# A change to a kernel

A Trainium2 kernel in raw Bass. Each change is traced through the code before it is run; then its result is given, and at the end why.

## The inputs

The reference program's inputs, by name, type and shape:

~~~text
x: float32 [12500, 96]
src: int32 [412500]
dst: int32 [412500]
edge_attr_4: float32 [412500, 4]
edge_weight1: float32 [412500, 1]
L0_gnn_W_l0: float32 [1, 96]
L0_gnn_b_l0: float32 [96]
L0_gnn_W_l1: float32 [96, 96]
L0_gnn_b_l1: float32 [96]
L0_gnn_W00: float32 [96, 96]
L0_gnn_b00: float32 [96]
L0_gnn_W01: float32 [96, 96]
L0_gnn_b01: float32 [96]
L0_gnn_W10: float32 [96, 96]
L0_gnn_b10: float32 [96]
L0_gnn_W11: float32 [96, 96]
L0_gnn_b11: float32 [96]
L1_gnn_W_node: float32 [96, 96]
L1_gnn_b_node: float32 [96]
L1_gnn_g_node: float32 [96]
L1_gnn_beta_node: float32 [96]
L1_gnn_W_edge: float32 [4, 96]
L1_gnn_b_edge: float32 [96]
L1_gnn_g_edge: float32 [96]
L1_gnn_beta_edge: float32 [96]
L1_gnn_W_msg: float32 [288, 96]
L1_gnn_b_msg: float32 [96]
L1_gnn_g_msg: float32 [96]
L1_gnn_beta_msg: float32 [96]
~~~

## The kernel

This version passes the check below. Parts that the changes do not touch are left out, as marked.

~~~python
from contextlib import ExitStack
import concourse.bass as bass
from concourse import mybir
F32 = mybir.dt.float32
BF16 = mybir.dt.bfloat16
I32 = mybir.dt.int32
U8 = mybir.dt.uint8
ALU = mybir.AluOpType
ACT = mybir.ActivationFunctionType
AX_X = mybir.AxisListType.X
P = 128
T = 26
W = 112
R = 32
CH = 4
CHUNKS = [(t, min(CH, T - t)) for t in range(0, T, CH)]
NC_ = len(CHUNKS)
V = 4
U = 2
LEAD = 2
EARLY = 2
NB = 4
Q = V * NC_
QH = U * NC_
NODE_TILES = 2
UN = 10
EPS = 1e-5
def slabs_of(edges):
    return -(-edges // (T * P * V)) * V
def inner_steps(n, npad, slabs):
    halves, step = slabs // U, NODE_TILES * P
    steps = min((n * (halves - 1) // halves - P) // step, npad // step, halves - 1)
# ... lines 33 to 43 stand in the diff
    first, last = GROUPS[g]
    return CHUNKS[first][0], sum(CHUNKS[last])
def pool_tiles(tiles, j, g):
    by_hand = [t for slab, t, _ in HAND[:tiles] if slab == j]
    return [t for t in range(*group_tiles(g)) if t not in by_hand]
def need(eng, sem, count):
    if not isinstance(count, int) or count > 0:
        eng.wait_ge(sem, count)
def opening(k):
    return isinstance(k, int) and k == 0
def repeat(eng, n, body):
    body(0)
    if n > 1:
        with eng.Fori(1, n) as k:
            body(k)
def phases(eng, iters, start, body):
    body(0, 0)
    for lo, hi, late in ((1, start, 0), (start, min(start + 1, iters), 1), (start + 1, iters, 2)):
        if lo < hi:
            with eng.Fori(lo, hi) as k:
                body(k, late)
class Marks:
    def __init__(self, sem, *names):
        self.sem, self.names = sem, names
    def of(self, ins):
        ins.then_inc(self.sem, 1)
    def wait(self, eng, name, i):
        eng.wait_ge(self.sem, len(self.names) * i + self.names.index(name) + 1)
def staged(eng, iters, width, plan, ahead=None, start=None, side=()):
    parts = V // U
    half = width // parts
    def beside(k, late, q):
        h, at = q // half, q % half
        for place, stage in side:
            if late > 0 and place == at:
                stage((k - start) * parts + h)
            if (late > 1 or (late and h)) and place == at + half:
                stage((k - start) * parts + h - 1)
    def body(k, late):
        if ahead:
            ahead(k)
        for q in range(width):
            beside(k, late, q)
            for lag, stage in plan:
                if q >= lag:
                    stage(k, q - lag)
                elif not opening(k):
                    stage(k - 1, q - lag + width)
    phases(eng, iters, iters if start is None else start, body)
    for place, stage in side:
        if place >= half and start < iters:
            stage((iters - start) * parts - 1)
    for q in range(max(lag for lag, _ in plan)):
        for lag, stage in plan:
            if q < lag:
                stage(iters - 1, width + q - lag)
def chunk(q):
    t0, nt = CHUNKS[q % NC_]
    return q // NC_, q % NC_, t0, nt
def gnn_kernel(nc, a, out):
    NPAD, C = a["x_rows"].shape
    N = a["nodes"]
    E = a["edges"]
    S = slabs_of(E)
    ITERS = S // V
    STEP = NODE_TILES * P
    STEPS = NPAD // STEP
    TILES = NPAD // P
    EPAD = S * T * P
    C1 = C + 1
    D = a["ea_nat"].shape[0]
# ... lines 115 to 118 left out
    PAIRS = V // U
# ... lines 120 to 123 left out
    with ctx:
# ... lines 125 to 142 left out
        rel = sb("rel", [P, S * T])
# ... lines 144 to 148 left out
        hand_i = [sb(f"hand_i{h}", [1, P], I32) for h in range(len(HAND))]
# ... lines 150 to 182 left out
        hand_at = nc.dram_tensor("hand_at", (len(HAND), ITERS * P), I32, kind="Internal").ap()
# ... lines 184 to 188 left out
        near = nc.dram_tensor("near", (S, T * P), BF16, kind="Internal").ap()
        early_idx = [sb(f"early_idx{j}", [P, T], I32) for j in range(V)]
        early_got = [sb(f"early_got{j}", [P, T * C]) for j in range(EARLY)]
        next_pass = {p: {f"idx{j}": nc.alloc_semaphore(f"{p}_idx{j}") for j in range(V)} for p in ("last", "conv1")}
        early = {n: nc.alloc_semaphore(f"early_{n}") for j in range(EARLY) for n in (f"got{j}{g}" for g in range(len(GROUPS)))}
        early["handin"] = nc.alloc_semaphore("early_handin")
        early |= {n: nc.alloc_semaphore(f"early_{n}") for n in ("const", "cols", "nearout", *(f"idx{j}" for j in range(V)))}
# ... lines 196 to 223 left out
        class Preparation:
            def __init__(self, where):
                self.dst_i = sb("dst_i", [P, S * T], I32, where)
                self.dst_n = sb("dst_n", [S, T * P], I32, where)
                self.near_f = sb("near_f", [S, T * P], F32, where)
                self.inside = sb("inside", [P, T * P], BF16, where)
# ... lines 230 to 236 left out
                self.near_b = sb("near_b", [S, T * P], BF16, where)
                self.hand_n = [sb(f"hand_n{h}", [ITERS, P], I32, where) for h in range(len(HAND))]
            def gathers(self, gp, s):
                for j in range(EARLY):
                    gp.wait_ge(early[f"idx{j}"], 16)
                    for g in range(len(GROUPS)):
                        for t in range(*group_tiles(g)):
                            gather(gp, a["x_rows"], early_got[j], early_idx[j], t, early[f"got{j}{g}"])
            def loads(self, sp, s):
                dst_i, dst_n, heads, heads_s, due = self.dst_i, self.dst_n, self.heads, self.heads_s, self.due
                for j in range(V):
# ... lines 248 to 257 left out
            def load_hand_nodes(self, sp):
                for n, (slab, t, _) in zip(self.hand_n, HAND):
                    src = a["src_t"].rearrange("(k v) p t -> k v p t", v=V)[:, slab, :, t:t + 1]
                    sp.dma_start(n[:].rearrange("k (p i) -> k p i", i=1), src, allow_slow_non_contiguous=True).then_inc(early["handin"], 16)
            def hand_places(self, v, sem):
                v.wait_ge(early["handin"], 16 * len(HAND))
# ... lines 264 to 278 left out
            def windows(self, v, s, base_bank, count_bank):
# ... lines 280 to 303 left out
                rel3 = rel[:].rearrange("p (s t) -> p s t", t=T)
                go(v.tensor_tensor(rel3, rel3, base_bank.unsqueeze(2).to_broadcast([P, S, T]), ALU.subtract))
                done()
                def count(at, x, bound):
                    go(v.tensor_scalar(inside[0:x.shape[0], 0:x.shape[1]], x, bound, 0.0, ALU.is_ge, ALU.add,
# ... lines 309 to 327 left out
                go(v.tensor_scalar(tmp[0:1, 2:3], tmp[0:1, 4:5], tmp[0:1, 6:7], float(2 * E), ALU.add, ALU.is_equal))
# ... lines 329 to 335 left out
        def edge_pass(name, table, y=None, split_edges=False, stats=False, last=False):
# ... lines 337 to 339 left out
            HANDS = HAND_OF[name]
# ... lines 341 to 343 left out
            with ExitStack() as st:
# ... lines 345 to 359 left out
                got = early_got + [sb(f"{name}_got{j}", [P, T * C + SPARE], F32, st) for j in range(EARLY, V)]
                AT = 64 if stats else 0
                row = [sb(f"{name}_row{r}", [AT + K, T * P], BF16, st) for r in range(U)]
# ... lines 363 to 367 left out
                dst = sb(f"{name}_dst", [P, T], F32, st)
                off = sb(f"{name}_off", [P, CH], F32, st)
                if last:
# ... lines 371 to 378 left out
                    q_idx = sb(f"{name}_q_idx", [P, T], I32, st)
# ... lines 380 to 396 left out
                if not last:
                    z = sb(f"{name}_z", [C1, STEP], F32, st)
                    END = STEPS - inner_steps(N, NPAD, S)
                    assert END % 2 == 0 and 2 * STEP <= 512
                    def end_part(at, n, parts=P):
                        return [got[V - 1 - w][0:parts, at:at + n] for w in range(END // 2)]
                    z_end, rows_end = end_part(0, 2 * STEP, C1), end_part(2 * STEP, 2 * WIDE)
                    if stats:
                        at = 2 * STEP + 2 * WIDE
                        xs_end, nf_end, sq_end = (end_part(at + i * WIDE, WIDE) for i in range(3))
                        at += 3 * WIDE
                        mv_end, parts_end = end_part(at, 2 * TW), end_part(at + 2 * TW, 6 * TW)
                        rstd_end, shift_end = end_part(at + 8 * TW, TW), end_part(at + 9 * TW, TW)
                if split_edges:
                    cols = sb("cols", [C, STEP], F32, st)
                    rows_out = sb("h1_out", [P, NODE_TILES * C], F32, st)
                ps = pools(st, hid=1, pre=2, win=2, own=1, **(dict(feat=1, node=1) if stats else dict(f=1, tot=1) if last else dict(node=1, e=1)))
                if split_edges:
                    pieces = -(-COLS // 512)
                    wide = -(-COLS // pieces)
                    cuts = [(x[:, 0:min(wide, COLS - c * wide)], slice(c * wide, min((c + 1) * wide, COLS)))
                            for c, x in enumerate([*ps["hid"], *ps["pre"], *ps["win"], *ps["node"], *ps["own"]][:pieces])]
                    assert len(cuts) == pieces and D * PIECE <= 512
                if split_edges:
                    base_bank, count_bank = ps["e"][0][:, 0:S], ps["e"][0][:, S:S + 4]
                iota = ps["own"][0][:, CH * C:CH * C + P]
                squares = ps["own"][0][:, 0:CH * C]
                turned = [x[:, 512 - W:512] for x in ps["win"]]
                s = Sems(st, name)
                s.update(early if split_edges else next_pass[name])
                following = None if last else next_pass["conv1" if split_edges else "last"]
                block = st.enter_context(nc.Block())
                NEAR = 3
                def left(k, q):
                    return Q * k + q - 1
                def turn(k, j):
                    return PAIRS * k + j // U
                def load_rows(sp, r, slab):
                    src, n = (ea_parts, 3 * D + 1) if last else (w_parts, 4)
                    at = bass.ds(slab * (T * P), T * P)
                    for i in range(3):
                        sp.dma_start(row[r][AT + i * n:AT + (i + 1) * n, :], src[:, at]).then_inc(s[f"row{r}"], 16)
                    if last:
                        sp.dma_start(row[r][KE:KE + 1, :], near[bass.ds(slab, 1), :]).then_inc(s[f"row{r}"], 16)
                    if stats:
                        for i in range(3):
                            n = 3 * D + 1
                            sp.dma_start(srow[r][i * n:(i + 1) * n, :], ea_parts[:, at]).then_inc(s[f"srow{r}"], 16)
                ROWS = 16 * (4 if last else 3)
                def load_idx(sp, j, slab):
                    load_slab_idx(sp, idx[j], slab, s[f"idx{j}"])
                def load_hand(sp, h, k):
                    sp.dma_start(hand_i[h][:], hand_at[h:h + 1, bass.ds(k * P, P)]).then_inc(s[f"hand_idx{h}"], 16)
                def store_hand_places(sp):
                    sp.wait_ge(s["hand_made"], len(HAND))
                    for h, n in enumerate(prep.hand_n):
                        sp.dma_start(hand_at[h:h + 1, :].rearrange("o (k p) -> (o k) p", p=P), n[:]).then_inc(s["hand_kept"], 16)
                    for x in (h1_all, p_all):
                        sp.dma_start(x[NPAD:NPAD + 1, :], ones[0:1, 0:C]).then_inc(s["hand_kept"], 16)
                    sp.wait_ge(s["hand_kept"], 16 * (len(HAND) + 2))
                def fetch_rows(sp, k, j, final):
                    for (slab, t, _), h, lo, hi in hand_rows(HANDS, j):
                        sp.wait_ge(s[f"hand_idx{h}"], 16 * (k + 1))
                        sp.nop(nofuse=True)
                        if not opening(k):
                            sp.wait_ge(s["add"], Q * (k - 1) + NC_ * slab + t // CH + 1)
                        sp.nop(nofuse=True)
                        to = got[slab][:].bitcast(U8)
                        for at in range(lo, hi, BATCH):
                            end = min(at + BATCH, hi)
                            _, places = nc.values_load_multi_w_load_instructions(
                                hand_i[h][0:1, at:end], engines=(mybir.EngineType.SP,), min_val=0, max_val=4 * C * (NPAD - 1),
                                skip_runtime_bounds_check_because="src names rows of the table, and the padding its last one")
# ... lines 470 to 476 stand in the diff
                        act.wait_ge(s["hand_kept"], 16 * (len(HAND) + 2))
                    act.dma_start(hand_act[:, ACT_FROM:P], hand_at[ACT_TILE:ACT_TILE + 1, bass.ds(k * P + ACT_FROM, P - ACT_FROM)]
                                  ).then_inc(s["act_idx"], 16)
                places_act = [None]
                def act_rows(act, k, q):
                    if HANDS <= ACT_TILE:
                        return
                    slab, t, _ = HAND[ACT_TILE]
                    if q == 0:
                        load_act_places(act, k)
                    if q not in ACT_CHUNKS:
                        return
                    n = (q - ACT_CHUNKS[0]) * ACT_ROWS
                    at = ACT_FROM + n
                    if n == 0:
                        act.wait_ge(s["act_idx"], 16 * (k + 1))
                        act.nop(nofuse=True)
                        if not opening(k):
                            act.wait_ge(s["add"], Q * (k - 1) + NC_ * slab + t // CH + 1)
                            act.nop(nofuse=True)
                    if n % ACT_LOADS == 0:
                        _, places_act[0] = nc.values_load_multi_w_load_instructions(
                            hand_act[0:1, at:at + ACT_LOADS], engines=(mybir.EngineType.Activation,), min_val=0, max_val=4 * C * (NPAD - 1),
                            skip_runtime_bounds_check_because="src names rows of the table, and the padding its last one")
                    to = got[slab][:].bitcast(U8)
                    for p in range(at, at + ACT_ROWS):
                        place = places_act[0][(p - ACT_FROM) % ACT_LOADS]
                        act.dma_start(to[p:p + 1, 4 * t * C:4 * t * C + ROW_B],
                                      bytes_of[bass.ds(place, ROW_B)].unsqueeze(0)).then_inc(s[f"hand{ACT_TILE}"], 16)
                w_hid = w_hid1 if last else w_hid0_at if stats else w_hid0
                def hidden(pe, r, q, n):
                    t0, nt = CHUNKS[q % NC_]
                    need(pe, s["rhid"], n)
                    if last:
                        need(pe, s["hot_t"], n)
                    pe.matmul(ps["hid"][0][0:HC, 0:nt * P], w_hid[:], row[r][AT:AT + K, t0 * P:(t0 + nt) * P],
                              start=True, stop=True).then_inc(s["hid"], 1)
                def features(pe, r, q, b, n, free):
                    t0, nt = CHUNKS[q % NC_]
                    need(pe, s["rf"], n)
                    pe.matmul(ps["feat"][0][0:C, 0:nt * P], w_hid1[0:KE, 0:C], srow[r][:, t0 * P:(t0 + nt) * P],
                              start=True, stop=True).then_inc(s["f"], 1)
                def relu_hidden(act, q, b, n, free):
                    nt = CHUNKS[q % NC_][1]
                    act.wait_ge(s["hid"], n + 1)
                    need(act, s["pre"], free)
                    act.activation(hid[b][0:C, 0:nt * P], ps["hid"][0][0:C, 0:nt * P], ACT.Relu).then_inc(s["rhid"], 1)
                def relu_features(act, q, b, n, free):
                    nt = CHUNKS[q % NC_][1]
                    act.wait_ge(s["f"], n + 1)
                    need(act, s["bn"], free)
                    act.activation(feat[b][:, 0:nt * P], ps["feat"][0][0:C, 0:nt * P], ACT.Relu).then_inc(s["rf"], 1)
                def tiles_of(x, nt, stride):
                    return x[:, 0:nt * stride].rearrange("p (t c) -> p t c", c=stride)[:, :, 0:C]
                def part_of(q, i, nt):
                    at = part[q % NB][:, i * CH * C1:i * CH * C1 + nt * C1]
                    return at.rearrange("p (t c) -> p t c", c=C1)
                def relu_message(act, q, b, n, free, part_free):
                    nt = CHUNKS[q % NC_][1]
                    m3 = tiles_of(ps["pre"][b], nt, C)
                    act.wait_ge(s["add"], n + 1)
                    if last:
                        need(act, s["sq"], free)
                        act.activation(tiles_of(msg[b], nt, C), m3, ACT.Relu).then_inc(s["msg"], 1)
                    need(act, s["seg"], part_free)
                    act.activation(part_of(q, 0, nt)[:, :, 0:C], m3, ACT.Relu).then_inc(s["part0"], 1)
                def subtract_first(v, q, b, n):
                    nt = CHUNKS[q % NC_][1]
                    v.wait_ge(s["part0"], n + 1)
                    m3 = tiles_of(ps["pre"][b], nt, C)
                    v.scalar_tensor_tensor(out=m3, in0=m3, scalar=0.0, in1=part_of(q, 0, nt)[:, :, 0:C],
# ... lines 548 to 571 left out
                def batch_statistics(v, slab, q, b, n):
# ... lines 573 to 578 left out
                    if c == NC_ - 1:
                        v.wait_ge(s["bn"], n + 1)
                        need(v, s["keep"], slab)
                        v.nop(nofuse=True)
# ... lines 583 to 585 left out
                def add_gathered(v, j, q, b, n):
# ... lines 587 to 589 left out
                    v.tensor_tensor(at, at, got[j][:, t0 * C:(t0 + nt) * C], ALU.add).then_inc(s["add"], 1)
                def add_squares(v, q, b, n):
# ... lines 592 to 594 left out
                    v.tensor_tensor(squares[:, 0:nt * C], squares[:, 0:nt * C], sq[b][:, 0:nt * C], ALU.add).then_inc(s["sumsq"], 1)
                def prepare(v):
# ... lines 597 to 621 left out
                    if split_edges:
# ... lines 623 to 630 left out
                        for x, m, to in ((hid_f[0], pick[0], w_hid0[:]), (hid_f[1], pick[1], w_hid1[0:KE, 0:C])):
# ... lines 632 to 635 left out
                            go(v.scalar_tensor_tensor(out=hid_t[0:K, :], in0=hid_p[1][0:K, :], scalar=m[:, 1:2],
                                                      in1=hid_t[0:K, :], op0=ALU.mult, op1=ALU.add))
                            done()
                            go(v.scalar_tensor_tensor(out=to, in0=hid_p[2][0:K, :], scalar=m[:, 2:3], in1=hid_t[0:K, :],
                                                      op0=ALU.mult, op1=ALU.add))
# ... lines 641 to 651 left out
                def fold_edges(v):
# ... lines 653 to 656 left out
                    go(v.tensor_tensor(slab_sq[:], slab_sq[:], mv3[:, 1, :], ALU.add))
                    done()
                    go(v.tensor_reduce(tmp[0:C, 8:9], mv3[:, 0, :], AX_X, ALU.add))
                    go(v.tensor_reduce(tmp[0:C, 9:10], slab_sq[:], AX_X, ALU.add))
                    done()
                    go(v.tensor_scalar(tmp[0:C, 8:10], tmp[0:C, 8:10], float(T * P) / E, None, ALU.mult))
# ... lines 663 to 671 left out
                def norm_nodes(v):
                    go, done = chain(v, s["norm"])
                    for i in range(2):
                        go(v.tensor_tensor(tot[:, i * C:(i + 1) * C], acc[i][:, 0:C], acc[i][:, C:2 * C], ALU.add))
# ... lines 676 to 708 left out
                def load_features(sp, i):
                    sp.wait_ge(s["step"], i + 1)
                    sp.nop(nofuse=True)
# ... lines 712 to 757 left out
                def store_h1(i):
                    on_dve.wait(nc.scalar, "rows", i)
                    nc.scalar.nop(nofuse=True)
# ... lines 761 to 769 left out
                def store_pq(i):
                    on_pe.wait(nc.scalar, "pq", i)
                    nc.scalar.wait_ge(s["n_out"], 48 * i + 1)
                    nc.scalar.nop(nofuse=True)
# ... lines 774 to 776 left out
                    nc.scalar.nop(nofuse=True)
                    store_rows(nc.scalar, i, p_rows, rows_out[:, 0, :])
                    store_rows(nc.scalar, i, q_rows, rows_out[:, 1, :])
                def square_nf(i):
                    on_dve.wait(nc.scalar, "nf1", i)
                    on_act.of(nc.scalar.activation(nf_sq[:], nf[:], ACT.Square))
                    nc.scalar.nop(nofuse=True)
                    store_rows(nc.scalar, i, nf_rows, nf[:])
                def copy_rows(i):
                    on_pe.wait(nc.vector, "turn", i)
                    nc.vector.wait_ge(s["n_out"], 16 * i + 1)
                    nc.vector.nop(nofuse=True)
                    on_dve.of(nc.vector.tensor_copy(rows_out[:], ps["node"][0][:, 0:NODE_TILES * C]))
                def residual(i):
# ... lines 791 to 793 left out
                    on_dve.of(v.scalar_tensor_tensor(out=node_y(i), in0=ps["node"][0][:, 0:NODE_TILES * C], scalar=0.0,
                                                     in1=node_y(i), op0=ALU.max, op1=ALU.add))
# ... lines 796 to 799 left out
                    v.nop(nofuse=True)
                    for t in range(NODE_TILES):
                        on_dve.of(v.bn_aggr(mv_y[:, 2 * t:2 * t + 2], parts_y[:, t * 6:(t + 1) * 6]))
                def layer_norm(i):
# ... lines 804 to 810 left out
                    for t in range(NODE_TILES):
                        on_dve.of(v.tensor_scalar(xs[:, t * C:(t + 1) * C], y[:, bass.ds((i * NODE_TILES + t) * C, C)],
                                                  rstd[:, t:t + 1], shift[:, t:t + 1], ALU.mult, ALU.add))
                def relu_nf(i):
# ... lines 815 to 817 left out
                    v.nop(nofuse=True)
# ... lines 819 to 821 left out
                def add_nf(i):
                    v = nc.vector
                    on_dve.wait(v, "nf1", i)
                    on_dve.of(v.tensor_tensor(acc[0][:], acc[0][:], nf[:], ALU.add))
                    on_act.wait(v, "sq", i)
                    on_dve.of(v.tensor_tensor(acc[1][:], acc[1][:], nf_sq[:], ALU.add))
# ... lines 828 to 831 left out
                def add_features(i):
# ... lines 833 to 837 left out
                    on_dve.of(v.tensor_tensor(node_y(i), node_y(i), nf_in[:], ALU.add))
# ... lines 839 to 938 left out
                def vector_end(v):
# ... lines 940 to 947 left out
                    for w in ENDS:
                        v.wait_ge(s["e_b"], w + 1)
                        v.scalar_tensor_tensor(out=end_y(w), in0=ps["pre"][w][:, 0:WIDE], scalar=0.0, in1=end_y(w),
                                               op0=ALU.max, op1=ALU.add).then_inc(s["e_res"], 1)
# ... lines 952 to 958 left out
                    for w in ENDS:
# ... lines 960 to 965 left out
                        for t in range(TW):
                            v.tensor_scalar(xs_end[w][:, t * C:(t + 1) * C], end_y(w)[:, t * C:(t + 1) * C], rstd_end[w][:, t:t + 1],
                                            shift_end[w][:, t:t + 1], ALU.mult, ALU.add).then_inc(s["e_x"], 1)
                    for w in ENDS:
                        v.wait_ge(s["e_nf"], w + 1)
                        for t in range(TW):
                            tile = end_at(w) // P + t
                            v.tensor_scalar(nf_end[w][:, t * C:(t + 1) * C], one[w][:, t * C:(t + 1) * C], 0.0, is_node[:, tile:tile + 1],
                                            ALU.max, ALU.mult).then_inc(s["e_rf"], 1)
                    add_end(v, nf_end, acc[0], s["e_rf"], TW, s["e_acc0"])
                    add_end(v, sq_end, acc[1], s["e_sq"], 1, s["e_acc1"])
                def add_end(eng, x, to, ready, each, sem):
                    n = 0
                    for w in ENDS:
                        eng.wait_ge(ready, each * (w + 1))
                        for h in range(2):
                            need(eng, sem, n)
                            eng.tensor_tensor(to[:], to[:], x[w][:, h * NODE_TILES * C:(h + 1) * NODE_TILES * C],
                                              ALU.add).then_inc(sem, 1)
                            n += 1
                    eng.wait_ge(sem, n)
                def sync_end(sp):
                    if split_edges:
                        for w in ENDS:
                            sp.wait_ge(s["e_rows"], w + 1)
                            sp.dma_start(end_rows(h1_rows, w, TW), rows_of(rows_end[w], TW)).then_inc(s["e_out"], 16)
                        sp.wait_ge(s["e_out"], 16 * len(ENDS))
                        sp.wait_ge(s["n_out"], 16 * (STEPS - END) + 1)
                        return
                    sp.dma_start(p_rows[NPAD - 1:NPAD, :], none[:]).then_inc(s["pad"], 16)
                    for w in ENDS:
                        sp.wait_ge(s["e_rows"], 2 * (w + 1))
                        full = TW - (1 if w == len(ENDS) - 1 else 0)
                        sp.dma_start(end_rows(p_rows, w, full), rows_of(rows_end[w], full)).then_inc(s["e_out"], 16)
                        if full < TW:
                            sp.dma_start(p_rows[NPAD - P:NPAD - 1, :], rows_end[w][0:P - 1, full * C:TW * C]).then_inc(s["e_out"], 16)
                    for w in ENDS:
                        sp.wait_ge(s["e_rf"], TW * (w + 1))
                        sp.dma_start(end_rows(nf_rows, w, TW), rows_of(nf_end[w], TW)).then_inc(s["e_out"], 16)
                    sp.wait_ge(s["e_out"], 16 * (3 * len(ENDS) + 1))
                    sp.wait_ge(s["pad"], 16)
                    sp.wait_ge(s["n_out"], 48 * (STEPS - END) + 1)
                def gpsimd_end(gp):
                    if stats:
                        gp.wait_ge(s["e_a"], len(ENDS))
                        gp.memset(sums[0:C, NPAD - END * STEP:NPAD], 0.0).then_inc(s["e_clear"], 1)
                        gp.wait_ge(s["e_clear"], 1)
                def end_steps(eng):
                    if last:
                        node_steps(eng, (ITERS - START) * PAIRS, [])
                    else:
                        {nc.tensor: tensor_end, nc.scalar: scalar_end, nc.vector: vector_end, nc.sync: sync_end,
                         nc.gpsimd: gpsimd_end}[eng](eng)
                def node_steps(eng, lo, summed):
                    if eng is nc.sync:
                        if last:
                            if lo < STEPS:
                                with eng.Fori(lo, STEPS) as i:
                                    load_features(eng, i)
                        return
                    if eng is nc.gpsimd:
                        return
                    stages = node_stages(eng)
                    if eng is nc.tensor and not last:
                        for sem, count in summed:
                            eng.wait_ge(sem, count)
                        eng.nop(nofuse=True)
                    if stages and lo < STEPS:
                        with eng.Fori(lo, STEPS) as i:
                            for _, stage in stages:
                                stage(i)
                def sync_windows(sp):
                    def free(sem, k, j):
                        if not opening(k) or j >= U:
# ... lines 1040 to 1048 stand in the diff
                        load_idx(sp, j, k * V + j)
                    def next_idx(k, j, final):
                        if j + LEAD < V:
                            if not opening(k):
                                slab_idx(k, j + LEAD)
                        elif not final:
                            slab_idx(k + 1, j + LEAD - V)
                        elif not last:
                            landed(k + 1, j + LEAD - V)
                            load_slab_idx(sp, idx[j + LEAD - V], j + LEAD - V, following[f"idx{j + LEAD - V}"])
                    def slab_rows(k, j):
                        r = j % U
                        free("hid", k, j)
                        if stats:
                            free("f", k, j)
                        load_rows(sp, r, k * V + j)
                        if last:
                            free("pre", k, j)
                            _, firsts = nc.values_load_multi_w_load_instructions(
                                head_i[0:1, bass.ds((k * V + j) * NC_, NC_)], engines=(mybir.EngineType.SP,), min_val=0, max_val=N - R,
                                skip_runtime_bounds_check_because="head_i is clamped where it is made")
                            for c, h in enumerate(firsts):
                                sp.dma_start(w_q[r][C:C + R, c * C:(c + 1) * C], q_rows[bass.ds(h, R), :]).then_inc(s[f"q{r}"], 16)
                    if not split_edges:
                        for j in range(V - LEAD, V):
                            load_idx(sp, j, j)
                        for h in range(HANDS):
                            load_hand(sp, h, 0)
                    def body(k, late, final=False):
                        if split_edges:
                            load_piece(sp, k)
                            if opening(k):
                                sp.wait_ge(s["wout"], 48)
                        for j in range(V):
                            if late and last and j % U == 0:
                                load_features(sp, (k - START) * PAIRS + j // U)
                            next_idx(k, j, final)
                            slab_rows(k, j)
                            if split_edges and opening(k) and j == 0:
                                store_hand_places(sp)
                                for h in range(HANDS):
                                    load_hand(sp, h, 0)
                            fetch_rows(sp, k, j, final)
                        if split_edges:
                            store_parts(sp, k)
                    phases(sp, ITERS - 1, START, body)
                    body(ITERS - 1, 2, final=True)
                    if split_edges:
                        sp.wait_ge(s["init"], 1)
                        sp.dma_start(w_hid0_rows, w_hid0[:]).then_inc(s["whid"], 16)
                        sp.wait_ge(s["whid"], 16)
                        sp.wait_ge(s["eout"], 48 * ITERS)
                def load_piece(sp, k):
                    if not opening(k):
                        sp.wait_ge(s["estep"], k)
                        sp.nop(nofuse=True)
                    sp.dma_start(e_f[:].rearrange("p (d i) -> p d i", d=D),
                                 a["ea_nat"][:, :, bass.ds(k * PIECE, PIECE)].rearrange("d p i -> p d i")).then_inc(s["ef"], 16)
                def store_parts(sp, k):
                    sp.wait_ge(s["estep"], k + 1)
                    sp.nop(nofuse=True)
                    for i in range(3):
                        sp.dma_start(ea_parts[i * D:(i + 1) * D, :].rearrange("d (p i) -> p d i", p=P)[:, :, bass.ds(k * PIECE, PIECE)],
                                     e_p[:, i * D * PIECE:(i + 1) * D * PIECE].rearrange("p (d i) -> p d i", d=D)
                                     ).then_inc(s["eout"], 16)
                def copy_piece(act, k):
                    act.wait_ge(s["ef"], 16 * (k + 1))
                    need(act, s["estep"], k)
                    act.copy(ps["e"][0][:, 0:D * PIECE], e_f[:]).then_inc(s["ecopy"], 1)
                def split_piece(v, k):
                    v.wait_ge(s["ecopy"], k + 1)
                    need(v, s["eout"], 48 * k)
# ... lines 1121 to 1130 left out
                def gpsimd_windows(gp):
                    def close(k, q, i):
                        if i == 0:
                            sem, count = "seg", Q * k + q - 4 - (6 if opening(k) else 0)
                        elif i == 2:
                            sem, count = "pre", Q * k + q - 1 - (4 if opening(k) else 0)
                        else:
                            return
                        if not opening(k) or count > 0:
                            gp.wait_ge(s[sem], count)
                            gp.nop(nofuse=True)
                    def body(k, near=False):
                        for j in range(V):
                            for g, (_, end) in enumerate(GROUPS):
                                if not opening(k):
                                    gp.wait_ge(s["add"], Q * (k - 1) + NC_ * j + end + 1)
                                if g == 0:
                                    gp.wait_ge(s[f"idx{j}"], 16 * (k + 1))
                                gp.nop(nofuse=True)
                                if split_edges and opening(k) and j < EARLY:
                                    continue
                                for i, t in enumerate(pool_tiles(HANDS, j, g)):
                                    if near:
                                        close(k, NC_ * j + g, i)
                                    gather(gp, table, got[j], idx[j], t, s[f"got{j}{g}"])
# ... lines 1156 to 1161 left out
                def tensor_windows(pe):
                    def hidden_rows(k, q):
# ... lines 1164 to 1167 left out
                        hidden(pe, r, q, Q * k + q)
                        if stats:
                            if c == 0:
                                pe.wait_ge(s[f"srow{r}"], 48 * (turn(k, j) + 1))
                            features(pe, r, q, q % 2, Q * k + q, left(k, q))
                    def pre(k, q):
                        j, c, t0, nt = chunk(q)
                        pe.wait_ge(s["rhid"], Q * k + q + 1)
                        need(pe, s["part2"], left(k, q))
                        if last:
                            pe.wait_ge(s["hot_t"], Q * k + q + 1)
# ... lines 1179 to 1184 left out
                    def segment(k, q):
# ... lines 1186 to 1189 left out
                        pe.wait_ge(s["part2"], Q * k + q + 1)
                        pe.wait_ge(s["hot"], Q * k + q + 1)
                        for t in range(nt):
                            mm = sum_tile(pe, ps["win"][r], hot[q % 2], q, t, t0 + t == 0, t0 + t == T - 1)
                        mm.then_inc(s["seg"], 1)
                    def turn_window(k, q):
                        j, c, _, _ = chunk(q)
                        if c == NC_ - 1:
                            pe.wait_ge(s["wsum"], k * V + j + 1)
# ... lines 1199 to 1202 left out
                    staged(pe, ITERS, Q, [(0, hidden_rows), (1, pre), (4, turn_window), (3, segment)],
                           start=START, side=([] if last else [(4, summed)]) + node_stages(pe))
                def scalar_windows(act):
                    plan = [(0, lambda k, q: relu_hidden(act, q, q % 2, Q * k + q, left(k, q)))]
                    if stats:
                        plan += [(0, lambda k, q: relu_features(act, q, q % 2, Q * k + q, left(k, q)))]
                    def message(k, q):
                        part_free = Q * k + q - NB + 1
                        relu_message(act, q, q % 2, Q * k + q, left(k, q), part_free)
                    plan += [(2, lambda k, q: second_part(act, q, q % 2, Q * k + q)), (1, message)]
                    if last:
                        plan += [(1, lambda k, q: square_message(act, q, q % 2, Q * k + q, left(k, q)))]
                    plan += [(0, lambda k, q: act_rows(act, k, q))]
                    staged(act, ITERS, Q, plan, ahead=(lambda k: copy_piece(act, k)) if split_edges else None,
                           start=START, side=node_stages(act))
                def vector_windows(v):
                    def near_rows(k, q):
                        nt = chunk(q)[3]
                        v.wait_ge(s["hid"], Q * k + q + 1)
# ... lines 1222 to 1224 left out
                    def fold_window(k, q):
                        j, c, _, _ = chunk(q)
                        if c == NC_ - 1:
                            bank = ps["win"][j % U]
                            v.wait_ge(s["seg"], Q * k + q + 1)
                            need(v, s["turned"], k * V + j)
                            v.tensor_reduce(folded[:, 0:M], bank[0:W, 0:3 * M].rearrange("p (i c) -> p c i", i=3), AX_X,
                                            ALU.add).then_inc(s["wsum"], 1)
                    def add_window(k, q):
# ... lines 1234 to 1236 left out
                        b = v.value_load(base_i[0:1, bass.ds(k * V + j, 1)], min_val=0, max_val=N - W)
                        r = j % U
                        v.wait_ge(s["turned"], k * V + j + 1)
                        need(v, s[f"win{1 - r}"], turn(k, j) + r)
                        at = sums[0:M, bass.ds(b, W)]
                        if last:
                            v.tensor_reduce(slab_sum[:, bass.ds(k * V + j, 1)], turned[r][0:C, :], AX_X, ALU.add).then_inc(s["ssum"], 1)
                        v.tensor_tensor(at, at, turned[r][0:M, :], ALU.add).then_inc(s[f"win{r}"], 1)
                    def one_hot(k, q):
                        j, _, t0, nt = chunk(q)
                        need(v, s["seg"], left(k, q))
                        v.tensor_tensor(hot[q % 2][:, 0:nt * W].rearrange("p (t w) -> p t w", w=W),
                                        iota[:, 0:W].unsqueeze(1).to_broadcast([P, nt, W]),
                                        rel[:, bass.ds((k * V + j) * T + t0, nt)].unsqueeze(2).to_broadcast([P, nt, W]),
                                        ALU.is_equal).then_inc(s["hot"], 1)
                    def add_rows(k, q):
                        j, c, _, _ = chunk(q)
                        for g, (start, _) in enumerate(GROUPS):
                            if c == start:
                                v.wait_ge(s[f"got{j}{g}"], 16 * len(pool_tiles(HANDS, j, g)) * (k + 1))
                        for h, (slab, t, _) in enumerate(HAND[:HANDS]):
                            if (slab, t // CH) == (j, c):
                                v.wait_ge(s[f"hand{h}"], 16 * P * (k + 1))
                        add_gathered(v, j, q, q % 2, Q * k + q)
                    def add_constants(k, q):
                        j, c, _, _ = chunk(q)
                        if c == 0:
# ... lines 1264 to 1266 left out
                            v.tensor_tensor(at, at, ps["f"][0][C:C + R, 0:C].unsqueeze(1).to_broadcast([R, NC_, C]),
                                            ALU.add).then_inc(s[f"qc{r}"], 1)
                    plan = [(3, lambda k, q: third_part(v, q, q % 2, Q * k + q)),
# ... lines 1270 to 1272 left out
                    plan += [(2, lambda k, q: subtract_first(v, q, q % 2, Q * k + q))]
                    if stats:
                        plan += [(0, lambda k, q: batch_statistics(v, k * V + chunk(q)[0], q, q % 2, Q * k + q))]
                    plan += [(1, add_rows), (4, add_window)]
                    if last:
                        plan += [(0, add_constants), (2, lambda k, q: add_squares(v, q, q % 2, Q * k + q))]
                    staged(v, ITERS, Q, plan, ahead=(lambda k: split_piece(v, k)) if split_edges else None,
                           start=START, side=node_stages(v))
                NW = TILES
                def sync_general(sp):
# ... lines 1283 to 1292 left out
                    def body(k):
                        if not opening(k):
                            sp.wait_ge(s["slab"], k)
                            sp.nop(nofuse=True)
                        load_slab_idx(sp, idx[0], k, s["gidx"])
                        load_rows(sp, 0, k)
                    if split_edges:
                        for j in range(V):
                            sp.wait_ge(s[f"idx{j}"], 16)
                        for j in range(EARLY):
                            for g in range(len(GROUPS)):
                                t0, t1 = group_tiles(g)
                                sp.wait_ge(s[f"got{j}{g}"], 16 * (t1 - t0))
                    sp.nop(nofuse=True)
                    repeat(sp, S, body)
                def gpsimd_general(gp):
                    def body(k):
# ... lines 1310 to 1313 left out
                        gp.nop(nofuse=True)
                        for t in range(T):
                            gather(gp, table, got[0], idx[0], t, s["ggot"])
                            if last:
                                gather(gp, q_rows, got[1], q_idx, t, s["qgot"])
                    repeat(gp, S, body)
                def tensor_general(pe):
                    def body(k):
# ... lines 1322 to 1324 left out
                        for c, (t0, nt) in enumerate(CHUNKS):
# ... lines 1326 to 1336 left out
                            pe.nop(nofuse=True)
# ... lines 1338 to 1358 left out
                def vector_general(v):
                    if split_edges:
                        repeat(v, ITERS, lambda k: split_piece(v, k))
                    def body(k):
                        need(v, s["slab"], k)
                        v.tensor_scalar(dst[:], rel[:, bass.ds(k * T, T)], base_all[:, bass.ds(k, 1)], None,
                                        ALU.add).then_inc(s["dst"], 1)
# ... lines 1366 to 1368 left out
                        for c, (t0, nt) in enumerate(CHUNKS):
# ... lines 1370 to 1375 left out
                            if c == 0:
                                v.wait_ge(s["ggot"], 16 * T * (k + 1))
                            if last:
                                if c == 0:
                                    v.wait_ge(s["qgot"], 16 * T * (k + 1))
                                at = got[0][:, t0 * C:(t0 + nt) * C]
                                v.tensor_tensor(at, at, got[1][:, t0 * C:(t0 + nt) * C], ALU.add).then_inc(s["qadd"], 1)
                                v.wait_ge(s["qadd"], 2 * n + 1)
                                at3 = at.rearrange("p (t c) -> p t c", c=C)
                                v.tensor_tensor(at3, at3, c_all[:].unsqueeze(1).to_broadcast([P, nt, C]), ALU.add).then_inc(s["qadd"], 1)
# ... lines 1386 to 1389 left out
                            with v.Fori(0, NW) as w:
# ... lines 1391 to 1399 left out
                                v.tensor_tensor(at, at, ps["win"][0][0:M, 0:P], ALU.add).then_inc(s["win0"], 1)
# ... lines 1401 to 1405 left out
                    if last:
                        v.tensor_reduce(slab_sum[:, 0:1], sums[0:C, :], AX_X, ALU.add).then_inc(s["ssum"], 1)
# ... lines 1408 to 1433 left out
                def _(sp):
                    if split_edges:
# ... lines 1436 to 1445 left out
                        sp.nop(nofuse=True)
                    if stats:
# ... lines 1448 to 1450 left out
                        sp.nop(nofuse=True)
                    both(sp, sync_windows, sync_general)
                @block.gpsimd
                def _(gp):
                    if split_edges:
                        prep.gathers(gp, s)
                        gp.wait_ge(s["set_fits"], 1)
                        gp.nop(nofuse=True)
                    both(gp, gpsimd_windows, gpsimd_general)
                @block.tensor
                def _(pe):
# ... lines 1462 to 1472 left out
                    pe.nop(nofuse=True)
# ... lines 1474 to 1500 left out
                def _(v):
# ... lines 1502 to 1505 left out
                    if last:
                        v.wait_ge(s["sumsq"], HEADS)
                        v.tensor_reduce(sumsq[:], squares.rearrange("p (i c) -> p c i", c=C), AX_X, ALU.add).then_inc(s["summed"], 1)
# ... lines 1509 to 1524 left out
        def finish(y):
# ... lines 1526 to 1530 left out
            with ExitStack() as st:
# ... lines 1532 to 1553 left out
                def _(gp):
                    for h in range(HS):
                        gp.wait_ge(s["shift"], h + 1)
                        for t in shares(h)[2]:
                            gp.tensor_scalar(tile(t), tile(t), rstd[:, t:t + 1], shift[:, t:t + 1],
                                             ALU.mult, ALU.add).then_inc(s["pool"], 1)
# ... lines 1560 to 1592 left out
                def _(v):
                    def add_products(g):
                        v.wait_ge(s["pe"], g + 1)
                        v.tensor_tensor(group(g), group(g), ps["y"][g % BANKS][:, 0:BANK * C], ALU.add).then_inc(s["y"], 1)
# ... lines 1597 to 1612 left out
                    def normalize_last(h):
                        v.wait_ge(s["shift"], h + 1)
                        for t in shares(h)[1]:
                            v.tensor_scalar(tile(t), tile(t), rstd[:, t:t + 1], shift[:, t:t + 1],
                                            ALU.mult, ALU.add).then_inc(s["dve_n"], 1)
                    go, done = chain(v, s["dve"])
                    go(v.tensor_reduce(tmp[0:C, 8:9], slab_sum[:], AX_X, ALU.add))
# ... lines 1620 to 1653 left out
        edge_pass("conv0", a["x_rows"], split_edges=True)
        y = sb("y", [P, TILES * C])
        edge_pass("conv1", h1_rows, y, stats=True)
        edge_pass("last", p_rows, y, last=True)
        finish(y)
def kernel(x, src, dst, edge_attr_4, edge_weight1, **w):
# ... lines 1660 to 1665 left out
    EPAD = S * T * P
# ... lines 1667 to 1679 left out
    src_p = padded(src, EPAD, NPAD - 1).reshape(S, T, P)
    dst_p = padded(dst, EPAD, -1).reshape(S, T, P)
# ... lines 1682 to 1689 left out
    arrays = {
        "x_rows": rows,
        "x_tiles": rows.reshape(-1, P, C).transpose(1, 0, 2).reshape(P, -1),
        "x_cols": rows.T,
        "src_t": src_p.transpose(0, 2, 1),
        "dst_t": dst_p.transpose(2, 0, 1).reshape(P, S * T),
        "dst_n": dst_p.reshape(S, T * P),
# ... lines 1697 to 1700 left out
        "ea_nat": padded(edge_attr_4, EPAD, 0).T.reshape(D, P, -1),
# ... lines 1702 to 1704 left out
        "is_node": (np.arange(NPAD) < N).astype(f32).reshape(-1, P).T,
# ... lines 1706 to 1731 left out
~~~

## The check

Each version is built for the chip and then run in the instruction-level simulator with its race detector on. The run must end, and the outputs must be finite and agree with the reference within bounds. A version can fail by a data race, a semaphore race, a deadlock, NaN or inf, wrong values, a read of memory that it has not written, or a refusal by the build. The simulator fills memory that was never written with NaN and refuses most reads of bytes that still belong to an earlier tile. The race detector takes semaphore waits and drains, with what follows from them, as order. Queue order serves between TensorE's matmuls and transposes, except in the row-tile case below; on another engine it does not order a compute instruction's write after an earlier compute instruction's read, whatever the distance. It also counts as data races, when nothing orders them, two engines on one PSUM bank and 32-partition quadrant, reads included; two matmuls from different row tiles of one tiling mode into one bank and quadrant; and two Pool instructions in which different Q7 cores both read or both write the same 16 partitions, the cores being counted from each operand's start partition. A wait on an engine's compute instruction covers its earlier compute instructions. Most reads of SBUF or PSUM bytes last written under another tensor's name are refused, padding included.

## Change 1, to the kernel above

~~~diff
--- before.py
+++ after.py
@@ -33,11 +33,11 @@
     return max(steps // (V // U) * (V // U), 0)
 GROUPS = [(c, c) for c in range(NC_)]
 BATCH = 16
-HAND = [(V - 1, T - 1, ((1, 0, 32), (2, 32, 80), (3, 80, P))), (V - 2, T - 1, ((0, 0, 48), (1, 48, 80)))]
-HAND_OF = {"conv0": 2, "conv1": 2, "last": 1}
+HAND = [(V - 1, T - 1, ((1, 104, 112), (2, 112, P)))]
+HAND_OF = {"conv0": 1, "conv1": 1, "last": 1}
 ROW_BYTES = {"conv0": 384, "conv1": 384, "last": 384}
-ACT_TILE, ACT_FROM, ACT_ROWS, ACT_CHUNKS, ACT_LOADS = 1, 80, 3, range(1, 17), 12
-SPARE = 2
+ACT_TILE, ACT_FROM, ACT_ROWS, ACT_CHUNKS, ACT_LOADS = 0, 0, 4, range(1, 27), 8
+SPARE = 0
 def hand_rows(tiles, j):
     return [(HAND[h], h, lo, hi) for h in range(tiles) for at, lo, hi in HAND[h][2] if at == j]
 def group_tiles(g):
@@ -470,7 +470,7 @@
                             for p, place in zip(range(at, end), places):
                                 sp.dma_start(to[p:p + 1, 4 * t * C:4 * t * C + ROW_B],
                                              bytes_of[bass.ds(place, ROW_B)].unsqueeze(0)).then_inc(s[f"hand{h}"], 16)
-                        if hi == (ACT_FROM if h == ACT_TILE else P) and not final:
+                        if hi == P and not final:
                             load_hand(sp, h, k + 1)
                 def load_act_places(act, k):
                     if split_edges and opening(k):
@@ -1040,9 +1040,8 @@
                             sp.wait_ge(s[sem], Q * k + NC_ * (j - U + 1))
                             sp.nop(nofuse=True)
                     def landed(k, j):
-                        for g in range(len(GROUPS)):
-                            sp.wait_ge(s[f"got{j}{g}"], 16 * len(pool_tiles(HANDS, j, g)) * k)
-                            sp.nop(nofuse=True)
+                        sp.wait_ge(s["add"], Q * (k - 1) + NC_ * (j + 1))
+                        sp.nop(nofuse=True)
                     def slab_idx(k, j):
                         if not opening(k):
                             landed(k, j)
~~~

### Trace

1. The hunks, in diff order.
 - `HAND`: from two tiles (slab 3 and slab 2, tile 25) to one, slab 3 tile 25. SP pieces are rows 104..112 at j=1 and 112..128 at j=2. This resizes `hand_i`, `hand_at`, `hand_n` and alters `pool_tiles`.
 - `HAND_OF`: 1 in all passes, so conv0 and conv1 drop from 2.
 - `ACT_*`: tile 0, from row 0, 4 rows a chunk in chunks 1..26, 8 places a load. Touches `hand_act`, `act_idx`, `hand0`.
 - `SPARE`: 2 to 0, the width of `got[2]` and `got[3]`.
 - `fetch_rows`: `load_hand` for the next trip only when `hi == P`.
 - `landed`: the `got` waits become one wait on `add`.

2. Row coverage. T=26, CH=4 gives NC_=7 and Q=28. ACT runs q=1..26, n = 4(q-1) = 0..100, so rows 0..103. SP gives 8 + 16 rows, 104..127. The total is 128, each row once. `v.wait_ge(s[f"hand{h}"], 16 * P * (k + 1))` needs 2048 a trip: 104·16 + 24·16 = 2048. Could the next trip's increments fill the count? Both engines wait on `add` ≥ 28(k-1)+21+6+1 = 28k first, and that add follows the DVE wait on `hand0`. Closed.

3. ACT's places. `n % ACT_LOADS == 0` holds at n=0,8,...,96, which is q=1,3,...,25. The last load reads `hand_act[0:1, 96:104]`. Chunk q=26 (n=100) uses indices 100%8=4 to 7, loaded at q=25 of the same body. No list of registers crosses a loop body, because q=1 always reloads.

4. Is `hand_act` overwritten under a read? The read is at q=25, the new DMA at q=0 of the next trip. ACT's `relu_hidden` at q=26 increments `rhid`; PE's `hidden` for q=27 has `need(pe, s["rhid"], n)` with n=28k+27; ACT's `relu_hidden` at q=27 waits for `hid` 28k+28. That chain covers ACT's load at q=25 before q=0 issues the DMA. The first use waits `act_idx` ≥ 16(k+1). Closed by the `rhid`/`hid` chain.

5. Could ACT's `add` wait lock up? The tile moved from slab 2 to slab 3, so at q=1 ACT waits for all 28 adds of the previous trip. `message` has lag 1: at q=0 of trip k, ACT already ran `message(k-1, 27)`, whose `act.wait_ge(s["add"], n + 1)` is 28(k-1)+28 = 28k. The new wait is already met. In the other direction, `add_rows(k,27)` needs the rows. They are issued by q=26, when ACT has only waited on `message(k,25)`, that is `add` 28k+26. No cycle.

6. ACT in the last pass. `HANDS <= ACT_TILE` was 1 <= 1 and returned; it is now 1 <= 0, so ACT fetches there for the first time. `hand_at` was stored in conv0; the `hand_kept` wait sits in conv0's opening trip. `load_act_places` then fills `hand_act` before each trip's reads. The declaration of `hand_act` and the class `Sems` are in lines left out. The read `hand_act[0:1, at:...]` and write `hand_act[:, ACT_FROM:P]` imply one row of at least P columns, but where it is declared is not printed. In conv0, `hand_kept` counts 1 tile plus 2 padding rows: 16·3 = 48 = `16 * (len(HAND) + 2)`.

7. SP's reload of `hand_i[0]`. The pieces read at j=1 and j=2; only the second has `hi == P`, so one `load_hand` follows per trip and `hand_idx0` reaches 16(k+1). The values are in SP's registers before the row DMAs that use them as addresses, and the reload is issued after those on SP. Trip k+1 waits `hand_idx0` ≥ 16(k+2) at j=1 before reading. Closed. In conv0, `load_hand(sp, h, 0)` runs at j=0, before the first use at j=1.

8. `SPARE = 0`: does a row now run past `got[3]`? The last bytes are 4·25·C + ROW_B against 4·26·C. ROW_B's own line is left out; `ROW_BYTES` is 384. C is bounded: `CH * C + P` must fit a 512-word bank, so C ≤ 96. With TW=4 and WIDE=4C (two steps of two tiles per end part), `end_part` reaches 512 + 20C + 40, against 26C + 2 before, so C ≥ 92. Operands such as `ps["f"][0][C:C + R, 0:C]` start at partition C, which a quadrant start makes 96. A row is then 384 bytes: 9600 + 384 = 9984 = 4·2496, exactly the width. The end parts need 512 + 1920 + 40 = 2472 ≤ 2496. It closes, with ROW_B = 384 an inference from the dictionary.

9. `landed`: is the idx buffer free? Gathers of slab j in trip k-1 read `idx[j]`. DVE's `add_rows` waits every `got{j}{g}` at 16·len·k before that slab's adds, and SP now waits `add` ≥ 28(k-1)+7(j+1), the slab's last add. The Trainium skill's DMA page says the full completion count means the data has landed, so the gathers are over. The order follows transitively. The early gathers of conv0 are covered by the same `got` waits in trip 0. The calls start at k=1: `landed(1, 0)` is `add` ≥ 7.

10. Could the stronger wait deadlock SP? The four calls in trip k:
 - j=0: `landed(k,2)`, `add` ≥ 28(k-1)+21. Chunk 20 is added at DVE q=21; slab 3's rows were loaded in trip k-1.
 - j=1: `landed(k,3)`, `add` ≥ 28k. Chunk 27 of k-1 is added at DVE (k, q=0), where `near_rows` may want `hid` of chunk 0; `slab_rows(k,0)` came before. The `ahead` `split_piece(k)` needs `load_piece(k)`, at the head of this body.
 - j=2: `landed(k+1,0)`, `add` ≥ 28k+7. Chunk 6 is added at q=7, needing `hid` of chunk 7, slab 1, loaded at j=1.
 - j=3: `landed(k+1,1)`, `add` ≥ 28k+14. Chunk 13 at q=14 needs slab 2's rows, loaded at j=2.
 Pool needs idx2 and idx3 of trip k, issued at j=0 and j=1 from adds of trip k-1 only. In the last pass `load_features` stands before each `next_idx`, and side stages met at q=3 or q=17 use steps loaded at j=0 and j=2. The hand rows for chunk 27 are issued at j=1, 2, before anything waits for it.

11. Final trip: `landed(ITERS, 0)` asks `add` ≥ 28(ITERS-1)+7 and `landed(ITERS, 1)` +14, both reached without later SP work. The idx DMAs then use the following pass's semaphores, unchanged.

12. Pool: slab 2 now gathers tile 25 itself. Group 6 then holds tiles 24 and 25; DVE's wait uses the same `pool_tiles`, 32(k+1). Slab 3's group 6 keeps only tile 24. `close` with i=1 returns. The rows by hand go to tile 25's columns, disjoint from tile 24's. Early slabs 0 and 1 hold no hand tile, so `sync_general`'s `16 * (t1 - t0)` still agrees.

13. Weighing. No count disagrees and every new wait refers to an event that does not need the waiter. The riskiest new access is ACT's row writes into `got[3]` in chunks 1..26, closed by `act.wait_ge(s["add"], Q * (k - 1) + NC_ * slab + t // CH + 1)`, which `message(k-1, 27)` has already met. The remaining doubt lies in unseen declarations (`hand_act`, ROW_B, `hand_places`). The forecast is a pass.

Verdict before the run: it passes the check (chance of passing: 82 in 100).

### Result

The version passed the check. It also gave the right result on a Trainium2 chip.

## Why change 1 passed

A near version deadlocked:

~~~text
DeadlockException: Deadlock detected!
simulate(): machine quiescent with 7 timeline(s) still parked — deadlock:
  The program has branches, so an instruction said to be still to come may never run.
  Core 0: SP is stuck at I-374 (EventSemaphore, just before kernel.py:467): conv0_hand_idx0 (Sem152) is 16 and must be >= 32. Everything found on this core that adds to it has run; SP I-200 (DMACopy, kernel.py:449) is the last in program order.
[cut]
~~~

From that version to this one:

~~~diff
--- before.py
+++ after.py
@@ -37,5 +37,5 @@
 HAND_OF = {"conv0": 1, "conv1": 1, "last": 1}
 ROW_BYTES = {"conv0": 384, "conv1": 384, "last": 384}
-ACT_TILE, ACT_FROM, ACT_ROWS, ACT_CHUNKS, ACT_LOADS = 0, 0, 4, range(0, 26), 8
+ACT_TILE, ACT_FROM, ACT_ROWS, ACT_CHUNKS, ACT_LOADS = 0, 0, 4, range(1, 27), 8
 SPARE = 0
 def hand_rows(tiles, j):
@@ -471,5 +471,5 @@
                                 sp.dma_start(to[p:p + 1, 4 * t * C:4 * t * C + ROW_B],
                                              bytes_of[bass.ds(place, ROW_B)].unsqueeze(0)).then_inc(s[f"hand{h}"], 16)
-                        if hi == (ACT_FROM if h == ACT_TILE else P) and not final:
+                        if hi == P and not final:
                             load_hand(sp, h, k + 1)
                 def load_act_places(act, k):
~~~

The near version broke at SP's refill of `hand_i`. `fetch_rows` waits `sp.wait_ge(s[f"hand_idx{h}"], 16 * (k + 1))`, and one opening `load_hand(sp, h, 0)` gives only 16. Every later trip depends on `load_hand(sp, h, k + 1)`, so its condition must match the upper bound of one SP piece.

The new `HAND` has SP pieces ending at 112 and 128, with `ACT_FROM` 0 and `ACT_TILE` 0. The near version kept `hi == (ACT_FROM if h == ACT_TILE else P)`, which asks for `hi == 0`. No piece ends there, so no refill is ever issued. Its message says so: `conv0_hand_idx0` "is 16 and must be >= 32", the wait of trip 1, and everything found on the core that adds to it has run.

With `if hi == P and not final`, the piece 112..128 issues one refill a trip, and trip 1 finds 32. The kernel before the change was protected by its numbers: tile 1 was `ACT_TILE`, `ACT_FROM` was 80 and its last SP piece ended at 80, while tile 0's ended at P.

The rule, that a wait needs as many increments as it counts, follows from the code and the message. ACT's share fits too: 104 rows and SP's 24 make 128, hence 2048 on `hand0` a trip.

The trace in hindsight. Step 7 decided it: only the second piece has `hi == P`, so one refill follows in each trip but the final one. That is the line the near version lacked.

A slip, in step 7: "`hand_idx0` reaches 16(k+1)". After trip k's refill the count is 16(k+2): the opening load gives 16 and trip 0's refill makes 32. The step's next figure, the wait for 16(k+2), is right, so its conclusion stands. Step 10 overstates too: `load_features` does not stand before each `next_idx`, since `j % U == 0` puts it only at j=0 and j=2, which are the two loads the step's argument uses.

Step 8 rested on left-out lines for ROW_B, TW and WIDE. Step 6 left `hand_act`'s declaration open, and step 13 `hand_places`. The passes in the simulator and on the chip settle those doubts for this version.

To carry over. When a tile's rows are redivided between two issuing engines, check that any refill keyed to a piece's end still matches one piece per trip, and recount the semaphore for the second trip.
